# A change to a kernel

A Trainium2 kernel in raw Bass. Each change is traced through the code before it is run; then its result is given, and at the end why.

## The inputs

From the reference program:

~~~python
kernel_name = 'mk_seq_preln_d1_jaxref_r8_8eafc3'
~~~

The reference program's inputs, by name, type and shape:

~~~text
L0_attn_x: float32 [8, 512, 128]
L0_attn_in_proj_w: float32 [256, 128]
L0_attn_conv_w: float32 [128, 8]
L0_attn_conv_b: float32 [128]
L0_attn_x_proj_w: float32 [40, 128]
L0_attn_dt_proj_w: float32 [128, 8]
L0_attn_dt_proj_b: float32 [128]
L0_attn_A_log: float32 [128, 16]
L0_attn_D_param: float32 [128]
L0_attn_out_proj_w: float32 [128, 128]
L0_attn_ln1_g: float32 [128]
L0_attn_ln1_b: float32 [128]
L0_attn_ln2_g: float32 [128]
L0_attn_ln2_b: float32 [128]
L0_attn_w1: float32 [512, 128]
L0_attn_b1: float32 [512]
L0_attn_w2: float32 [128, 512]
L0_attn_b2: float32 [128]
L0_ffn_router_w: float32 [128, 8]
L0_ffn_w1: float32 [8, 128, 256]
L0_ffn_w2: float32 [8, 256, 128]
~~~

## The kernel

This version passes the check below.

~~~python
import concourse.bass as bass
from concourse import mybir
from contextlib import ExitStack
FP32 = mybir.dt.float32
FP32R = mybir.dt.float32r
BF16 = mybir.dt.bfloat16
ALU = mybir.AluOpType
ACT = mybir.ActivationFunctionType
AX = mybir.AxisListType
NB, T, D = 8, 512, 128
P = 128
NT = T // P
NS = 16
KC = 8
HF = 4
NE, FE = 8, 2
EPS_LN, EPS_TOP = 1e-5, 1e-9
BCP = 96
V_CONVB, V_DTB, V_D, V_G1, V_B1, V_G2, V_B2, V_FB, V_ALOG = 0, 1, 2, 3, 4, 5, 6, 7, 11
NV = V_ALOG + NS
R_DBX, R_H, R_HC = 2, 4, 8
FIRST_ROUND, FULL_FROM, FULL_TO, ROUNDS = -2, 4, NB - 2, NB + 3
NORMS, FRONT, SCAN, MIDDLE, EXPERT, TAIL = range(6)
def stages(i):
    out = []
    for b in (i + 2, i + 1, i, i - 1, i - 2, i - 3):
        if isinstance(b, int) and not 0 <= b < NB:
            b = None
        out.append(b)
    return out
def rounds(engine, body):
    for i in range(FIRST_ROUND, FULL_FROM):
        body(i)
    with engine.Fori(FULL_FROM, FULL_TO) as i:
        body(i)
    for i in range(FULL_TO, ROUNDS):
        body(i)
def mamba_moe(nc, x, vecs, in_wT, conv_rows, xbc_wT, xdt_w, dt_wT, out_wT, w1T, w2T, b2, router_w,
              moe_w1, moe_w2, identity, select, tie_limit, out):
    ctx = ExitStack()
    with ctx:
        def sb(name, shape, dt=FP32):
            return ctx.enter_context(nc.sbuf_tensor(name, shape, dt))
        def sem(name):
            return ctx.enter_context(nc.semaphore(name))
        vec = sb("vec", [P, NV])
        inw = sb("inw", [P, 2 * D])
        convw = sb("convw", [P, KC, D])
        xbcw = sb("xbcw", [P, BCP])
        xdtw = sb("xdtw", [8, D])
        dtw = sb("dtw", [8, D])
        deltaw = sb("deltaw", [P, D])
        outw = sb("outw", [P, D])
        f1w = sb("f1w", [P, HF * P])
        f2w = sb("f2w", [P, HF, D])
        b2row = sb("b2row", [1, D])
        ones = sb("ones", [1, P])
        rw = sb("rw", [P, NE])
        rwp = [sb(f"rwp{k}", [P, NE], FP32R) for k in range(2)]
        m1wp = [sb(f"m1wp{k}", [P, NE, FE * P], FP32R) for k in range(2)]
        m2w = sb("m2w", [P, NE, FE, D])
        ident = sb("ident", [P, P])
        sel = sb("sel", [BCP, 2 * NS], BF16)
        tie = sb("tie", [P, NE * NE])
        expA = sb("expA", [P, NS])
        negA = sb("negA", [P, NS])
        neghalf = sb("neghalf", [P, NT])
        xs = sb("xs", [P, NB * T])
        xa = sb("xa", [P, 4 * T])
        xc = sb("xc", [P, 2 * T])
        zs = sb("zs", [P, 2 * T])
        delta = sb("delta", [P, 2 * T])
        u = sb("u", [P, 2 * T])
        bc = sb("bc", [BCP, 2 * T], BF16)
        cw = sb("cw", [P, NB * NT * NE])
        stat = [sb(f"stat{k}", [P, NT, 6]) for k in range(4)]
        mv = [sb(f"mv{k}", [P, NT, 2]) for k in range(4)]
        vare = [sb(f"vare{k}", [P, NT]) for k in range(4)]
        rstd = [sb(f"rstd{k}", [P, NT]) for k in range(4)]
        xn1 = sb("xn1", [P, T])
        xnT = sb("xnT", [P, KC - 1 + T])
        resid = sb("resid", [BCP, T])
        midp = sb("midp", [BCP, T], BF16)
        reld = sb("reld", [P, T])
        expd = sb("expd", [P, T])
        onepd = sb("onepd", [P, T])
        lnd = sb("lnd", [P, T])
        dA = sb("dA", [P, NS, T])
        dBx = sb("dBx", [P, R_DBX, T])
        hs = sb("hs", [P, R_H, T])
        cs = sb("cs", [P, R_H, T])
        hC = sb("hC", [P, R_HC, T])
        quad = sb("quad", [P, 2, T])
        ysum = sb("ysum", [P, T])
        x1 = sb("x1", [P, T])
        xn2 = sb("xn2", [P, T])
        x2T = sb("x2T", [P, T])
        hid = sb("hid", [P, HF, T])
        x3T = [sb(f"x3T{k}", [P, T], FP32R) for k in range(2)]
        rmax = sb("rmax", [P, NT])
        rlog = sb("rlog", [P, NT, NE])
        rexp = sb("rexp", [P, NT, NE])
        rsum = sb("rsum", [P, NT])
        rinv = sb("rinv", [P, NT])
        prob = sb("prob", [P, NT, NE])
        pdif = sb("pdif", [P, NT, NE, NE])
        pbef = sb("pbef", [P, NT, NE * NE])
        rank = sb("rank", [P, NT, NE])
        topp = sb("topp", [P, NT, NE])
        tsum = sb("tsum", [P, NT])
        tsafe = sb("tsafe", [P, NT])
        tinv = sb("tinv", [P, NT])
        hm = sb("hm", [P, 2 * FE, T])
        ym = sb("ym", [P, 2, T])
        convb = ym[:, :, :].rearrange("p a (k e) -> p (a k) e", e=D)
        m1w = hid[:, :, :].rearrange("p k (e f) -> p (k e) f", f=FE * P)
        def bank(name):
            return ctx.enter_context(nc.psum_tensor(name, [P, T], FP32))
        pBC = [bank(f"pBC{k}") for k in range(3)]
        pG = [bank("pG0"), bank("pG1")]
        pH = [bank("pH0"), bank("pH1")]
        pO = bank("pO")
        w_loaded, x0_loaded, xr_loaded, wb_loaded = sem("w_loaded"), sem("x0_loaded"), sem("xr_loaded"), sem("wb_loaded")
        consts_set, expA_done, negA_done, convw_done = sem("consts_set"), sem("expA_done"), sem("negA_done"), sem("convw_done")
        deltaw_mm, deltaw_done = sem("deltaw_mm"), sem("deltaw_done")
        stats_done = [sem(f"stats_done{k}") for k in range(4)]
        mv_done = [sem(f"mv_done{k}") for k in range(4)]
        vare_done = [sem(f"vare_done{k}") for k in range(4)]
        rstd_done = [sem(f"rstd_done{k}") for k in range(4)]
        norm_done = [sem(f"norm_done{k}") for k in range(4)]
        t1_mm, xnT_done, conv_mm, xc_done = sem("t1_mm"), sem("xnT_done"), sem("conv_mm"), sem("xc_done")
        z_mm, zs_done, bc_mm, bchi_done = sem("z_mm"), sem("zs_done"), sem("bc_mm"), sem("bchi_done")
        resid_done, midp_done, bc_done = sem("resid_done"), sem("midp_done"), sem("bc_done")
        delta_mm, delta_read, expd_done, lnd_done = sem("delta_mm"), sem("delta_read"), sem("expd_done"), sem("lnd_done")
        onepd_done, limit_done, g_done, glim_done, relu_e_done, delta_done, u_done = (
            sem("onepd_done"), sem("limit_done"), sem("g_done"), sem("glim_done"), sem("relu_e_done"),
            sem("delta_done"), sem("u_done"))
        B_mm, C_mm, cs_done, dA_done, dBx_done = sem("B_mm"), sem("C_mm"), sem("cs_done"), sem("dA_done"), sem("dBx_done")
        scan_done, hC_done, quad_done, quarter_done, ysum_done = (
            sem("scan_done"), sem("hC_done"), sem("quad_done"), sem("quarter_done"), sem("ysum_done"))
        yg_done, out_mm, x1_done, xx_done = sem("yg_done"), sem("out_mm"), sem("x1_done"), sem("xx_done")
        t2_mm, x2T_done, hid_mm, hid_done, ffn_mm, res_done = (
            sem("t2_mm"), sem("x2T_done"), sem("hid_mm"), sem("hid_done"), sem("ffn_mm"), sem("res_done"))
        t3_mm, x3hi_done, x3T_done = sem("t3_mm"), sem("x3hi_done"), sem("x3T_done")
        m1w_split, rw_split = sem("m1w_split"), sem("rw_split")
        router_mm, rlog_done, rexp_done, rchain, cw_done = (
            sem("router_mm"), sem("rlog_done"), sem("rexp_done"), sem("rchain"), sem("cw_done"))
        ehid_mm, silu_done, eout_mm, ym_done, acc_done = (
            sem("ehid_mm"), sem("silu_done"), sem("eout_mm"), sem("ym_done"), sem("acc_done"))
        stored = sem("stored")
        parted = {e.engine: sem(f"parted{k}") for k, e in enumerate((nc.scalar, nc.vector, nc.gpsimd))}
        def of(t, b, n=T):
            places = t.shape[1] // n
            return t[:, bass.ds((b if places == NB else b % places) * n, n)]
        def tok(ap, j):
            return ap[:, j * D:(j + 1) * D]
        def apart(engine):
            engine.sem_inc(parted[engine.engine], 1)
        def B_bank(n):
            return pBC[2 * n % 3 if n < NS - 1 else 2]
        def C_bank(n):
            return pBC[(2 * n + 1) % 3 if n != NS - 2 else 0]
        def state_at(st, m):
            return (st[SCAN], m) if m < NS else (st[FRONT], m - NS)
        FRONT_LOADS = 9
        BACK_LOADS = 7
        block = ctx.enter_context(nc.Block())
        xv = x.rearrange("b (j p) d -> p b j d", p=P)
        ov = out.rearrange("b (j p) d -> p b j d", p=P)
        xs4 = xs[:, :].rearrange("p (b j d) -> p b j d", b=NB, j=NT)
        @block.sync
        def _(sp):
            sp.dma_start(xs4[:, 0], xv[:, 0]).then_inc(x0_loaded, 16)
            sp.dma_start(vec[:, :], vecs).then_inc(w_loaded, 16)
            sp.dma_start(ident[:, :], identity).then_inc(w_loaded, 16)
            sp.dma_start(inw[:, :], in_wT).then_inc(w_loaded, 16)
            sp.dma_start(convb, conv_rows.unsqueeze(0).broadcast_to([P, KC, D])).then_inc(w_loaded, 16)
            sp.dma_start(xbcw[:, :], xbc_wT).then_inc(w_loaded, 16)
            sp.dma_start(xdtw[:, :], xdt_w).then_inc(w_loaded, 16)
            sp.dma_start(dtw[:, :], dt_wT).then_inc(w_loaded, 16)
            sp.dma_start(sel[:, :], select).then_inc(w_loaded, 16)
            sp.dma_start(tie[:, :], tie_limit).then_inc(w_loaded, 16)
            sp.dma_start(xs4[:, 1:NB], xv[:, 1:NB]).then_inc(xr_loaded, 16)
            sp.dma_start(outw[:, :], out_wT).then_inc(wb_loaded, 16)
            sp.dma_start(f1w[:, :], w1T).then_inc(wb_loaded, 16)
            sp.dma_start(f2w[:, :, :], w2T).then_inc(wb_loaded, 16)
            sp.dma_start(b2row[:, :], b2).then_inc(wb_loaded, 16)
            sp.dma_start(rw[:, :], router_w).then_inc(wb_loaded, 16)
            sp.dma_start(m1w, moe_w1).then_inc(wb_loaded, 16)
            sp.dma_start(m2w[:, :, :, :], moe_w2).then_inc(wb_loaded, 16)
            with sp.Fori(0, NB) as b:
                sp.wait_ge(acc_done, b * NE + NE)
                sp.dma_start(ov[:, bass.ds(b, 1)], xs4[:, bass.ds(b, 1)]).then_inc(stored, 16)
            sp.wait_ge(stored, 16 * NB)
        HIDDEN_AT = [2, 4, 6, 8, 10, 12, 14, 16]
        SILU_AT = [3, 5, 7, 9, 11, 13, 15, 17]
        OUT_AT = [5, 7, 9, 11, 13, 15, 17, 19]
        WEIGH_AT = [6, 8, 10, 12, 14, 16, 18, 20]
        CONV_AT = (14, 14, 15, 15, 16, 16, 17, 18)
        FFN_AT = (12, 12, 13, 13)
        BANK = dict(t1=0, conv=0, bc=0, delta=0, h1=0, h3=0, t3=1, router=1, out=1, z=1, t2=1, h0=1, h2=1, ffn=1)
        def experts_at(slots, n, st):
            for e, slot in enumerate(slots):
                if slot < NS and slot == n and st[EXPERT] is not None:
                    yield st[EXPERT], e
                if slot >= NS and slot - NS == n and st[TAIL] is not None:
                    yield st[TAIL], e
        @block.tensor
        def _(pe):
            turns = [("t3", (1,), EXPERT, 1, x3T_done, 1, 1), ("out", (2,), MIDDLE, 1, x1_done, 1, 1),
                     ("delta", (3,), FRONT, 0, delta_read, 1, 1), ("z", (3,), FRONT, 1, zs_done, 1, 1),
                     ("router", (4,), EXPERT, 1, rlog_done, 1, 1), ("bc", (5,), FRONT, 0, resid_done, 1, 1),
                     ("t2", (6,), MIDDLE, 1, x2T_done, 1, 1), ("h0", (7,), MIDDLE, 1, hid_done, HF, 1),
                     ("h1", (8,), MIDDLE, 0, hid_done, HF, 2), ("h2", (9,), MIDDLE, 1, hid_done, HF, 3),
                     ("h3", (10,), MIDDLE, 0, hid_done, HF, 4), ("t1", (11,), NORMS, 0, xnT_done, 1, 1),
                     ("ffn", FFN_AT, MIDDLE, 1, res_done, 1, 1), ("conv", CONV_AT, NORMS, 0, xc_done, 1, 1)]
            assert [(t[0], t[3]) for t in turns if t[3] != BANK[t[0]]] == []
            def wait_bank(i, k):
                for back in range(1, 2 * len(turns)):
                    j = k - back
                    r = i if j >= 0 else i - 1
                    if isinstance(r, int) and r < FIRST_ROUND:
                        return
                    _, _, stage, at, read, per, nth = turns[j % len(turns)]
                    b = stages(r)[stage]
                    if at == turns[k][3] and b is not None:
                        pe.wait_ge(read, b * per + nth)
                        return
            def transpose4(dst, src, done):
                for j in range(NT):
                    last = nc.tensor.transpose(tok(dst, j), tok(src, j), ident[:, :])
                last.then_inc(done, 1)
            pe.wait_ge(w_loaded, 16 * FRONT_LOADS)
            nc.tensor.matmul(pG[0][:, 0:D], xdtw[:, :], dtw[:, :], start=True, stop=True).then_inc(deltaw_mm, 1)
            pe.wait_ge(deltaw_done, 1)
            def product(name, b, part):
                pg = pG[BANK[name]]
                if name == "router":
                    pe.wait_ge(x3T_done, b + 1)
                    if isinstance(b, int) and b == 0:
                        pe.wait_ge(rw_split, 2)
                    for j in range(NT):
                        for k, (a, w) in enumerate(((0, 0), (0, 1), (1, 0))):
                            last = nc.tensor.matmul(pg[:, j * NE:(j + 1) * NE], x3T[a][:, j * P:(j + 1) * P],
                                                    rwp[w][:, :], start=(k == 0), stop=(k == 2))
                    last.then_inc(router_mm, 1)
                elif name == "out":
                    pe.wait_ge(yg_done, b + 1)
                    for j in range(NT):
                        last = nc.tensor.matmul(tok(pg, j), ysum[:, j * P:(j + 1) * P], outw[:, :], start=True, stop=True)
                    last.then_inc(out_mm, 1)
                elif name == "t1":
                    pe.wait_ge(norm_done[1], b + 1)
                    transpose4(pg, xn1, t1_mm)
                elif name == "t2":
                    pe.wait_ge(norm_done[2], b + 1)
                    transpose4(pg, xn2, t2_mm)
                elif name == "t3":
                    pe.wait_ge(norm_done[3], b + 1)
                    transpose4(pg, xn2, t3_mm)
                elif name == "conv":
                    if part == 0:
                        pe.wait_ge(xnT_done, b + 1)
                        if isinstance(b, int) and b == 0:
                            pe.wait_ge(convw_done, 1)
                    last = nc.tensor.matmul(pg[:, :], convw[:, part, :], xnT[:, part:part + T],
                                            start=(part == 0), stop=(part == KC - 1))
                    if part == KC - 1:
                        last.then_inc(conv_mm, 1)
                elif name == "z":
                    nc.tensor.matmul(pg[:, :], inw[:, D:2 * D], xnT[:, KC - 1:], start=True, stop=True).then_inc(z_mm, 1)
                elif name == "bc":
                    nc.tensor.matmul(pg[0:BCP, :], xbcw[:, :], of(xc, b), start=True, stop=True).then_inc(bc_mm, 1)
                elif name == "delta":
                    pe.wait_ge(xc_done, b + 1)
                    nc.tensor.matmul(pg[:, :], deltaw[:, :], of(xc, b), start=True, stop=True).then_inc(delta_mm, 1)
                elif name == "ffn":
                    if part == 0:
                        pe.wait_ge(hid_done, HF * b + HF)
                    for k in range(HF):
                        nc.tensor.matmul(tok(pg, part), hid[:, k, part * P:(part + 1) * P], f2w[:, k, :],
                                         start=(k == 0), stop=False)
                    last = nc.tensor.matmul(tok(pg, part), ones[:, :], b2row[:, :], start=False, stop=True)
                    if part == NT - 1:
                        last.then_inc(ffn_mm, 1)
                else:
                    k = int(name[1])
                    if k == 0:
                        pe.wait_ge(x2T_done, b + 1)
                    nc.tensor.matmul(pg[:, :], f1w[:, k * P:(k + 1) * P], x2T[:, :], start=True, stop=True).then_inc(hid_mm, 1)
            def broadcast(row, bank, b, done):
                nc.tensor.matmul(bank[:, :], sel[:, row:row + 1].broadcast_to([BCP, P]), of(bc, b), start=True, stop=True).then_inc(done, 1)
            def broadcast_B(b, n):
                later = not isinstance(b, int) or b >= 1
                if n == 0:
                    pe.wait_ge(bc_done, 2 * b + 2)
                    if later:
                        pe.wait_ge(cs_done, b * NS - 1)
                elif n == 1:
                    if later:
                        pe.wait_ge(dBx_done, b * NS)
                elif n == NS - 1:
                    pe.wait_ge(dBx_done, b * NS + n - 1)
                else:
                    pe.wait_ge(cs_done, b * NS + n - 1)
                broadcast(n, B_bank(n), b, B_mm)
            def broadcast_C(b, n):
                if n == 0:
                    if not isinstance(b, int) or b >= 1:
                        pe.wait_ge(cs_done, b * NS)
                elif n == NS - 2:
                    pe.wait_ge(cs_done, b * NS + n)
                else:
                    pe.wait_ge(dBx_done, b * NS + n)
                broadcast(NS + n, C_bank(n), b, C_mm)
            def expert_hidden(b, e):
                if e == 0:
                    pe.wait_ge(x3T_done, b + 1)
                    if isinstance(b, int) and b == 0:
                        pe.wait_ge(m1w_split, 2)
                for f in range(FE):
                    if not isinstance(b, int) or b * NE + e >= 1:
                        pe.wait_ge(silu_done, b * NE * FE + e * FE + f - 1)
                    for k, (w, a) in enumerate(((0, 0), (1, 0), (0, 1))):
                        last = nc.tensor.matmul(pH[f][:, :], m1wp[w][:, e, f * P:(f + 1) * P], x3T[a][:, :],
                                                start=(k == 0), stop=(k == 2))
                    last.then_inc(ehid_mm, 1)
            def expert_out(b, e):
                pe.wait_ge(silu_done, b * NE * FE + e * FE + 2)
                if not isinstance(b, int) or b * NE + e >= 1:
                    pe.wait_ge(ym_done, b * NE + e)
                for j in range(NT):
                    for f in range(FE):
                        last = nc.tensor.matmul(tok(pO, j), hm[:, (e % 2) * FE + f, j * P:(j + 1) * P], m2w[:, e, f, :],
                                                start=(f == 0), stop=(f == FE - 1))
                last.then_inc(eout_mm, 1)
            def body(i):
                st = stages(i)
                if isinstance(i, int) and i == 1:
                    pe.wait_ge(wb_loaded, 16 * BACK_LOADS)
                for n in range(NS):
                    b, m = state_at(st, n + 1)
                    if b is not None:
                        broadcast_C(b, m)
                    b, m = state_at(st, n + 2)
                    if b is not None:
                        broadcast_B(b, m)
                    for k, (name, slots, stage, *_) in enumerate(turns):
                        for part, slot in enumerate(slots):
                            b = st[stage] if slot < NS else st[stage + 1]
                            if slot % NS == n and b is not None:
                                if part == 0:
                                    wait_bank(i, k)
                                product(name, b, part)
                    for b, e in experts_at(HIDDEN_AT, n, st):
                        expert_hidden(b, e)
                    for b, e in experts_at(OUT_AT, n, st):
                        expert_out(b, e)
            rounds(pe, body)
        @block.scalar
        def _(act):
            act.wait_ge(w_loaded, 16 * FRONT_LOADS)
            nc.scalar.activation(expA[:, :], vec[:, V_ALOG:V_ALOG + NS], ACT.Exp).then_inc(expA_done, 1)
            act.wait_ge(deltaw_mm, 1)
            nc.scalar.activation(deltaw[:, :], pG[0][:, 0:D], ACT.Copy).then_inc(deltaw_done, 1)
            DECAYS_BEFORE = {4: (10, 11, 12), 5: (13, 14, 15), 14: (18, 19, 20, 21, 22), 15: (23, 24, 25)}
            DECAYS_AFTER = {13: (16, 17)}
            def decay(b, n):
                if n == 0:
                    act.wait_ge(delta_done, b + 1)
                    if isinstance(b, int) and b == 0:
                        act.wait_ge(negA_done, 1)
                if not isinstance(b, int) or b >= 1:
                    act.wait_ge(scan_done, (b - 1) * NS + n + 1)
                apart(act)
                nc.scalar.activation(dA[:, n, :], of(delta, b), ACT.Exp,
                                     scale=negA[:, n:n + 1]).then_inc(dA_done, 1)
            def body(i):
                st = stages(i)
                norms, front, middle, expert = st[NORMS], st[FRONT], st[MIDDLE], st[EXPERT]
                for n in range(NS):
                    b, m = state_at(st, n + 1)
                    if b is not None:
                        act.wait_ge(C_mm, b * NS + m + 1)
                        if not isinstance(b, int) or NS * b + m >= R_H:
                            act.wait_ge(hC_done, b * NS + m - R_H + 1)
                        nc.scalar.activation(cs[:, m % R_H, :], C_bank(m)[:, :], ACT.Copy).then_inc(cs_done, 1)
                    if norms is not None and n == 11:
                        act.wait_ge(t1_mm, norms + 1)
                        if isinstance(norms, int) and norms == 0:
                            act.wait_ge(consts_set, 1)
                        else:
                            act.wait_ge(z_mm, norms)
                            act.wait_ge(conv_mm, norms)
                        nc.scalar.activation(xnT[:, KC - 1:], pG[BANK["t1"]][:, :], ACT.Identity,
                                             scale=vec[:, V_G1:V_G1 + 1], bias=vec[:, V_B1:V_B1 + 1]).then_inc(xnT_done, 1)
                    if expert is not None and n == 1:
                        act.wait_ge(t3_mm, expert + 1)
                        if not isinstance(expert, int) or expert >= 1:
                            act.wait_ge(ehid_mm, expert * NE * FE)
                        nc.scalar.activation(x3T[0][:, :], pG[BANK["t3"]][:, :], ACT.Copy).then_inc(x3hi_done, 1)
                    if front is not None and n == 2:
                        act.wait_ge(conv_mm, front + 1)
                        if not isinstance(front, int) or front >= 2:
                            act.wait_ge(ysum_done, 4 * front - 7)
                            act.wait_ge(u_done, front - 1)
                            act.wait_ge(delta_mm, front - 1)
                            act.wait_ge(bc_mm, front - 1)
                        apart(act)
                        nc.scalar.activation(of(xc, front), pG[BANK["conv"]][:, :], ACT.Silu,
                                             bias=vec[:, V_CONVB:V_CONVB + 1]).then_inc(xc_done, 1)
                    if front is not None and n == 3:
                        act.wait_ge(z_mm, front + 1)
                        if not isinstance(front, int) or front >= 2:
                            act.wait_ge(yg_done, front - 1)
                        apart(act)
                        nc.scalar.activation(of(zs, front), pG[BANK["z"]][:, :], ACT.Silu).then_inc(zs_done, 1)
                    if front is not None and n == 6:
                        act.wait_ge(bc_mm, front + 1)
                        apart(act)
                        nc.scalar.activation(of(bc, front), pG[BANK["bc"]][0:BCP, :], ACT.Copy).then_inc(bchi_done, 1)
                    if front is not None and n == 3:
                        bias = vec[:, V_DTB:V_DTB + 1]
                        act.wait_ge(delta_mm, front + 1)
                        nc.scalar.activation(expd[:, :], pG[BANK["delta"]][:, :], ACT.Abs, bias=bias)
                        nc.scalar.activation(reld[:, :], pG[BANK["delta"]][:, :], ACT.Relu, bias=bias).then_inc(delta_read, 1)
                    if middle is not None and n == 6:
                        act.wait_ge(t2_mm, middle + 1)
                        nc.scalar.activation(x2T[:, :], pG[BANK["t2"]][:, :], ACT.Identity, scale=vec[:, V_G2:V_G2 + 1],
                                             bias=vec[:, V_B2:V_B2 + 1]).then_inc(x2T_done, 1)
                    if front is not None and n == 4:
                        act.wait_ge(delta_read, front + 1)
                        nc.scalar.activation(expd[:, :], expd[:, :], ACT.Exp, scale=-1.0).then_inc(expd_done, 1)
                    if front is not None and n == 8:
                        act.wait_ge(expd_done, front + 1)
                        nc.scalar.activation(lnd[:, :], expd[:, :], ACT.Ln, bias=1.0).then_inc(lnd_done, 1)
                    for m in DECAYS_BEFORE.get(n, ()):
                        b, m = state_at(st, m)
                        if b is not None:
                            decay(b, m)
                    if expert is not None and n == 5:
                        act.wait_ge(rlog_done, expert + 1)
                        nc.scalar.activation(rexp[:, :, :], rlog[:, :, :], ACT.Exp).then_inc(rexp_done, 1)
                    for b, e in experts_at(SILU_AT, n, st):
                        for f in range(FE):
                            act.wait_ge(ehid_mm, b * NE * FE + e * FE + f + 1)
                            if not isinstance(b, int) or b * NE + e >= 2:
                                act.wait_ge(eout_mm, b * NE + e - 1)
                            nc.scalar.activation(hm[:, (e % 2) * FE + f, :], pH[f][:, :], ACT.Silu).then_inc(silu_done, 1)
                    if middle is not None and 7 <= n < 7 + HF:
                        k = n - 7
                        act.wait_ge(hid_mm, middle * HF + k + 1)
                        if isinstance(middle, int) and middle == 0:
                            act.wait_ge(m1w_split, 2)
                        nc.scalar.activation(hid[:, k, :], pG[BANK[f"h{k}"]][:, :], ACT.Relu,
                                             bias=vec[:, V_FB + k:V_FB + k + 1]).then_inc(hid_done, 1)
                    if front is not None and n == 9:
                        act.wait_ge(resid_done, front + 1)
                        nc.scalar.activation(midp[64:96, :], resid[64:96, :], ACT.Copy).then_inc(midp_done, 1)
                        apart(act)
                        nc.scalar.activation(bc[32:64, bass.ds(front % 2 * T, T)], resid[32:64, :], ACT.Copy).then_inc(bc_done, 1)
                    for m in DECAYS_AFTER.get(n, ()):
                        b, m = state_at(st, m)
                        if b is not None:
                            decay(b, m)
            rounds(act, body)
        @block.vector
        def _(dve):
            nc.vector.memset(xnT[:, 0:KC - 1], 0.0)
            nc.vector.memset(ones[:, :], 1.0)
            nc.vector.memset(neghalf[:, :], -0.5).then_inc(consts_set, 1)
            def split(parts, whole, done):
                nc.vector.tensor_copy(parts[0], whole).then_inc(done, 1)
                dve.wait_ge(done, 1)
                nc.vector.tensor_tensor(parts[1], whole, parts[0].bitcast(FP32), ALU.subtract).then_inc(done, 1)
            def statistics(k, b, src):
                apart(dve)
                for j in range(NT):
                    last = nc.vector.bn_stats(stat[k][:, j, :], tok(src, j))
                last.then_inc(stats_done[k], 1)
                dve.wait_ge(stats_done[k], b + 1)
                apart(dve)
                for j in range(NT):
                    last = nc.vector.bn_aggr(mv[k][:, j, :], stat[k][:, j, :])
                last.then_inc(mv_done[k], 1)
            def normalise(k, b, dst, src):
                dve.wait_ge(rstd_done[k], b + 1)
                apart(dve)
                for j in range(NT):
                    last = nc.vector.tensor_scalar(tok(dst, j), tok(src, j), mv[k][:, j, 0:1], rstd[k][:, j:j + 1],
                                                   ALU.subtract, ALU.mult)
                last.then_inc(norm_done[k], 1)
            def drive(b, n):
                if n == 0:
                    dve.wait_ge(u_done, b + 1)
                dve.wait_ge(B_mm, b * NS + n + 1)
                if not isinstance(b, int) or NS * b + n >= R_DBX:
                    dve.wait_ge(scan_done, b * NS + n - R_DBX + 1)
                nc.vector.tensor_tensor(dBx[:, n % R_DBX, :], of(u, b), B_bank(n)[:, :], ALU.mult).then_inc(dBx_done, 1)
            SUM_AT = (7, 11, 13)
            def sum_states(b, q):
                a = 4 * q % R_HC
                dve.wait_ge(hC_done, b * NS + 4 * q + 4)
                if not isinstance(b, int) or 4 * b + q >= 1:
                    dve.wait_ge(ysum_done, 4 * b + q)
                nc.vector.tensor_tensor(quad[:, :, :], hC[:, a:a + 2, :], hC[:, a + 2:a + 4, :], ALU.add).then_inc(quad_done, 1)
                dve.wait_ge(quad_done, 4 * b + q + 1)
                nc.vector.tensor_tensor(quad[:, 0, :], quad[:, 0, :], quad[:, 1, :], ALU.add).then_inc(quarter_done, 1)
                dve.wait_ge(quarter_done, 4 * b + q + 1)
                if q == 0:
                    if not isinstance(b, int) or b >= 1:
                        dve.wait_ge(out_mm, b)
                    nc.vector.scalar_tensor_tensor(out=ysum[:, :], in0=of(xc, b), scalar=vec[:, V_D:V_D + 1],
                                                   in1=quad[:, 0, :], op0=ALU.mult, op1=ALU.add).then_inc(ysum_done, 1)
                else:
                    nc.vector.tensor_tensor(ysum[:, :], ysum[:, :], quad[:, 0, :],
                                            ALU.add).then_inc(ysum_done, 1)
            def router_head(b):
                dve.wait_ge(router_mm, b + 1)
                logits = pG[BANK["router"]][:, 0:NT * NE].rearrange("p (j e) -> p j e", j=NT)
                nc.vector.tensor_reduce(rmax[:, :], logits, AX.X, ALU.max).then_inc(rchain, 1)
                dve.wait_ge(rchain, R_CHAIN * b + 1)
                nc.vector.tensor_tensor(rlog[:, :, :], logits, rmax[:, :].unsqueeze(2).broadcast_to([P, NT, NE]),
                                        ALU.subtract).then_inc(rlog_done, 1)
            def router_tail(b):
                count = [1]
                def link(op):
                    count[0] += 1
                    op.then_inc(rchain, 1)
                    dve.wait_ge(rchain, R_CHAIN * b + count[0])
                def over_experts(t):
                    return t[:, :].unsqueeze(2).broadcast_to([P, NT, NE])
                dve.wait_ge(rexp_done, b + 1)
                link(nc.vector.tensor_reduce(rsum[:, :], rexp[:, :, :], AX.X, ALU.add))
                link(nc.vector.reciprocal(rinv[:, :], rsum[:, :]))
                link(nc.vector.tensor_tensor(prob[:, :, :], rexp[:, :, :], over_experts(rinv), ALU.mult))
                link(nc.vector.tensor_tensor(pdif[:, :, :, :], prob[:, :, :].unsqueeze(2).broadcast_to([P, NT, NE, NE]),
                                             prob[:, :, :].unsqueeze(3).broadcast_to([P, NT, NE, NE]), ALU.subtract))
                link(nc.vector.tensor_tensor(pbef[:, :, :], pdif[:, :, :, :].rearrange("p t e j -> p t (e j)"),
                                             tie[:, :].unsqueeze(1).broadcast_to([P, NT, NE * NE]), ALU.is_ge))
                link(nc.vector.tensor_reduce(rank[:, :, :], pbef[:, :, :].rearrange("p t (e j) -> p t e j", e=NE),
                                             AX.X, ALU.add))
                link(nc.vector.scalar_tensor_tensor(out=topp[:, :, :], in0=rank[:, :, :], scalar=2.0, in1=prob[:, :, :],
                                                    op0=ALU.is_lt, op1=ALU.mult))
                link(nc.vector.tensor_reduce(tsum[:, :], topp[:, :, :], AX.X, ALU.add))
                link(nc.vector.tensor_scalar(tsafe[:, :], tsum[:, :], EPS_TOP, None, ALU.max))
                link(nc.vector.reciprocal(tinv[:, :], tsafe[:, :]))
                assert count[0] == R_CHAIN
                nc.vector.tensor_tensor(of(cw, b, NT * NE).rearrange("p (j e) -> p j e", j=NT), topp[:, :, :],
                                        over_experts(tinv), ALU.mult).then_inc(cw_done, 1)
            def weigh(b, e):
                dve.wait_ge(eout_mm, b * NE + e + 1)
                if e == 0:
                    dve.wait_ge(cw_done, b + 1)
                if not isinstance(b, int) or b * NE + e >= 2:
                    dve.wait_ge(acc_done, b * NE + e - 1)
                w = of(cw, b, NT * NE).rearrange("p (j e) -> p j e", j=NT)[:, :, e:e + 1].broadcast_to([P, NT, D])
                nc.vector.tensor_tensor(ym[:, e % 2, :].rearrange("p (j d) -> p j d", j=NT),
                                        pO[:, :].rearrange("p (j d) -> p j d", j=NT), w, ALU.mult).then_inc(ym_done, 1)
            def body(i):
                st = stages(i)
                norms, front, scan, middle, expert = st[:TAIL]
                for n in range(NS):
                    b, m = state_at(st, n + 1)
                    if b is not None:
                        drive(b, m)
                    if scan is not None:
                        dve.wait_ge(dBx_done, scan * NS + n + 1)
                        dve.wait_ge(dA_done, scan * NS + n + 1)
                        if not isinstance(scan, int) or NS * scan + n >= R_H:
                            dve.wait_ge(hC_done, scan * NS + n - R_H + 1)
                        nc.vector.tensor_tensor_scan(hs[:, n % R_H, :], dA[:, n, :], dBx[:, n % R_DBX, :], 0.0,
                                                     ALU.mult, ALU.add).then_inc(scan_done, 1)
                    if n == 6 and expert is not None:
                        router_tail(expert)
                    for b, e in experts_at(WEIGH_AT, n, st):
                        weigh(b, e)
                    if n == 0 and middle is not None:
                        sum_states(middle, 3)
                    if n == 1 and expert is not None:
                        dve.wait_ge(x3hi_done, expert + 1)
                        nc.vector.tensor_tensor(x3T[1][:, :], pG[BANK["t3"]][:, :], x3T[0][:, :].bitcast(FP32),
                                                ALU.subtract).then_inc(x3T_done, 1)
                    if n == 2 and middle is not None:
                        dve.wait_ge(out_mm, middle + 1)
                        if not isinstance(middle, int) or middle >= 1:
                            dve.wait_ge(xx_done, middle)
                        nc.vector.tensor_tensor(x1[:, :], of(xa, middle), pG[BANK["out"]][:, :], ALU.add).then_inc(x1_done, 1)
                        dve.wait_ge(x1_done, middle + 1)
                        statistics(2, middle, x1)
                    if n == 4:
                        if middle is not None:
                            if not isinstance(middle, int) or middle >= 1:
                                dve.wait_ge(t3_mm, middle)
                            normalise(2, middle, xn2, x1)
                        if expert is not None:
                            router_head(expert)
                    if n == 7 and front is not None:
                        dve.wait_ge(bchi_done, front + 1)
                        nc.vector.tensor_tensor(resid[:, :], pG[BANK["bc"]][0:BCP, :], of(bc, front),
                                                ALU.subtract).then_inc(resid_done, 1)
                    if n == 8 and front is not None:
                        dve.wait_ge(expd_done, front + 1)
                        nc.vector.tensor_scalar(onepd[:, :], expd[:, :], 1.0, None, ALU.add).then_inc(onepd_done, 1)
                    if n == 11 and front is not None:
                        dve.wait_ge(midp_done, front + 1)
                        nc.vector.tensor_tensor(bc[64:96, bass.ds(front % 2 * T, T)], resid[64:96, :], midp[64:96, :],
                                                ALU.subtract).then_inc(bc_done, 1)
                    if n == 9 and front is not None:
                        dve.wait_ge(onepd_done, front + 1)
                        dve.wait_ge(lnd_done, front + 1)
                        nc.vector.scalar_tensor_tensor(out=lnd[:, :], in0=onepd[:, :], scalar=-1.0, in1=lnd[:, :],
                                                       op0=ALU.add, op1=ALU.subtract).then_inc(g_done, 1)
                        dve.wait_ge(g_done, front + 1)
                        dve.wait_ge(limit_done, front + 1)
                        nc.vector.scalar_tensor_tensor(out=lnd[:, :], in0=lnd[:, :], scalar=0.0, in1=of(u, front),
                                                       op0=ALU.max, op1=ALU.min).then_inc(glim_done, 1)
                    if n == 3 and norms is not None:
                        if isinstance(i, int) and i == FIRST_ROUND:
                            dve.wait_ge(x0_loaded, 16)
                        if isinstance(i, int) and i == FIRST_ROUND + 1:
                            dve.wait_ge(xr_loaded, 16)
                        statistics(0, norms, of(xs, norms))
                    if isinstance(i, int) and i == FIRST_ROUND + 1 and n == 6:
                        dve.wait_ge(expA_done, 1)
                        nc.vector.tensor_scalar(negA[:, :], expA[:, :], -1.0, None, ALU.mult).then_inc(negA_done, 1)
                        dve.wait_ge(wb_loaded, 16 * BACK_LOADS)
                        split([w[:, :] for w in rwp], rw[:, :], rw_split)
                        split([w[:, :, :] for w in m1wp], m1w, m1w_split)
                    if n == 5 and norms is not None:
                        normalise(0, norms, of(xa, norms), of(xs, norms))
                        dve.wait_ge(norm_done[0], norms + 1)
                        statistics(1, norms, of(xa, norms))
                    if n == 8 and norms is not None:
                        if not isinstance(norms, int) or norms >= 1:
                            dve.wait_ge(t1_mm, norms)
                        normalise(1, norms, xn1, of(xa, norms))
                    if n == 14 and middle is not None:
                        dve.wait_ge(ffn_mm, middle + 1)
                        dve.wait_ge(xx_done, middle + 1)
                        nc.vector.tensor_tensor(of(xs, middle), of(xs, middle), pG[BANK["ffn"]][:, :], ALU.add).then_inc(res_done, 1)
                        dve.wait_ge(res_done, middle + 1)
                        statistics(3, middle, of(xs, middle))
                    if scan is not None and n in SUM_AT:
                        sum_states(scan, SUM_AT.index(n))
                    if n == 15 and middle is not None:
                        dve.wait_ge(t2_mm, middle + 1)
                        normalise(3, middle, xn2, of(xs, middle))
            rounds(dve, body)
        @block.gpsimd
        def _(pool):
            pool.wait_ge(consts_set, 1)
            def inverse_deviation(k, b):
                pool.wait_ge(mv_done[k], b + 1)
                apart(pool)
                nc.gpsimd.tensor_scalar(vare[k][:, :], mv[k][:, :, 1], EPS_LN, 1.0, ALU.add, ALU.mult).then_inc(vare_done[k], 1)
                pool.wait_ge(vare_done[k], b + 1)
                nc.gpsimd.tensor_tensor(rstd[k][:, :], vare[k][:, :], neghalf[:, :], ALU.pow).then_inc(rstd_done[k], 1)
            def add_expert(b, e):
                pool.wait_ge(ym_done, b * NE + e + 1)
                if not isinstance(b, int) or b * NE + e >= 1:
                    pool.wait_ge(acc_done, b * NE + e)
                apart(pool)
                nc.gpsimd.tensor_tensor(of(xs, b), of(xs, b), ym[:, e % 2, :], ALU.add).then_inc(acc_done, 1)
            def body(i):
                st = stages(i)
                norms, front, scan, middle = st[NORMS], st[FRONT], st[SCAN], st[MIDDLE]
                for n in range(NS):
                    if scan is not None:
                        pool.wait_ge(scan_done, scan * NS + n + 1)
                        pool.wait_ge(cs_done, scan * NS + n + 1)
                        if not isinstance(scan, int) or NS * scan + n >= R_HC:
                            pool.wait_ge(quad_done, 4 * scan + n // 4 - 1)
                        nc.gpsimd.tensor_tensor(hC[:, n % R_HC, :], hs[:, n % R_H, :], cs[:, n % R_H, :],
                                                ALU.mult).then_inc(hC_done, 1)
                    if n == 0 and middle is not None:
                        pool.wait_ge(ysum_done, 4 * middle + 4)
                        apart(pool)
                        nc.gpsimd.tensor_tensor(ysum[:, :], ysum[:, :], of(zs, middle), ALU.mult).then_inc(yg_done, 1)
                    if n == 3 and middle is not None:
                        inverse_deviation(2, middle)
                    if n == 4 and middle is not None:
                        apart(pool)
                        nc.gpsimd.tensor_tensor(of(xs, middle), of(xs, middle), x1[:, :], ALU.add).then_inc(xx_done, 1)
                    if n == 4 and norms is not None:
                        inverse_deviation(0, norms)
                        if isinstance(i, int) and i == FIRST_ROUND:
                            pool.wait_ge(w_loaded, 16 * FRONT_LOADS)
                            nc.gpsimd.tensor_tensor(convw[:, :, :], inw[:, 0:D].unsqueeze(1).broadcast_to([P, KC, D]),
                                                    convb, ALU.mult).then_inc(convw_done, 1)
                    if n == 6 and norms is not None:
                        inverse_deviation(1, norms)
                    if n == 7 and front is not None:
                        pool.wait_ge(expd_done, front + 1)
                        apart(pool)
                        nc.gpsimd.tensor_tensor(of(u, front), expd[:, :], expd[:, :], ALU.mult).then_inc(limit_done, 1)
                        nc.gpsimd.tensor_tensor(reld[:, :], reld[:, :], expd[:, :], ALU.add).then_inc(relu_e_done, 1)
                    if n == 10 and front is not None:
                        pool.wait_ge(glim_done, front + 1)
                        pool.wait_ge(relu_e_done, front + 1)
                        apart(pool)
                        nc.gpsimd.tensor_tensor(of(delta, front), reld[:, :], lnd[:, :], ALU.subtract).then_inc(delta_done, 1)
                        pool.wait_ge(delta_done, front + 1)
                        apart(pool)
                        nc.gpsimd.tensor_tensor(of(u, front), of(delta, front), of(xc, front), ALU.mult).then_inc(u_done, 1)
                    if n == 14 and middle is not None:
                        inverse_deviation(3, middle)
                    for b, e in experts_at(WEIGH_AT, n, st):
                        add_expert(b, e)
            rounds(pool, body)
R_CHAIN = 11
def kernel(**inputs):
    import numpy as np
    import ml_dtypes
    import concourse.bacc as bacc
    from concourse.bass_utils import run_bass_kernel_spmd
    a = {k: np.asarray(v) for k, v in inputs.items()}
    g = lambda name: a["L0_attn_" + name]
    columns = [g("conv_b"), g("dt_proj_b"), g("D_param"), g("ln1_g"), g("ln1_b"), g("ln2_g"), g("ln2_b")]
    columns += list(g("b1").reshape(HF, P))
    xp = g("x_proj_w")
    arrays = dict(
        x=g("x"),
        vecs=np.concatenate([np.stack(columns, axis=1), g("A_log")], axis=1),
        in_wT=g("in_proj_w").T,
        conv_rows=g("conv_w").T,
        xbc_wT=np.concatenate([xp[8:40]] * 3, axis=0).T,
        xdt_w=xp[0:8],
        dt_wT=g("dt_proj_w").T,
        out_wT=g("out_proj_w").T,
        w1T=g("w1").T,
        w2T=g("w2").T.reshape(HF, P, D).transpose(1, 0, 2),
        b2=g("b2").reshape(1, D),
        router_w=a["L0_ffn_router_w"],
        moe_w1=a["L0_ffn_w1"].transpose(1, 0, 2),
        moe_w2=a["L0_ffn_w2"].reshape(NE, FE, P, D).transpose(2, 0, 1, 3),
        identity=np.eye(P, dtype=np.float32),
        select=(np.arange(BCP)[:, None] % 32 == np.arange(32)[None, :]).astype(ml_dtypes.bfloat16),
        tie_limit=np.broadcast_to(np.where(np.arange(NE)[None, :] < np.arange(NE)[:, None], np.float32(0),
                                           np.finfo(np.float32).tiny).reshape(1, NE * NE), (P, NE * NE)),
    )
    arrays = {k: np.ascontiguousarray(v) for k, v in arrays.items()}
    nc = bacc.Bacc("TRN2", target_bir_lowering=False, num_devices=1)
    args = [nc.dram_tensor(f"in_{k}", v.shape, mybir.dt.from_np(v.dtype), kind="ExternalInput").ap()
            for k, v in arrays.items()]
    out = nc.dram_tensor("out_0", (NB, T, D), FP32, kind="ExternalOutput").ap()
    mamba_moe(nc, *args, out)
    r = run_bass_kernel_spmd(nc, [{f"in_{k}": v for k, v in arrays.items()}], core_ids=[0])
    return r.results[0]["out_0"]
~~~

## The check

Each version is built for the chip and then run in the instruction-level simulator with its race detector on. The run must end, and the outputs must be finite and agree with the reference within bounds. A version can fail by a data race, a semaphore race, a deadlock, NaN or inf, wrong values, a read of memory that it has not written, or a refusal by the build. The simulator fills memory that was never written with NaN and refuses most reads of bytes that still belong to an earlier tile.

## Change 1, to the kernel above

~~~diff
--- before.py
+++ after.py
@@ -131,7 +131,7 @@
         t1_mm, xnT_done, conv_mm, xc_done = sem("t1_mm"), sem("xnT_done"), sem("conv_mm"), sem("xc_done")
         z_mm, zs_done, bc_mm, bchi_done = sem("z_mm"), sem("zs_done"), sem("bc_mm"), sem("bchi_done")
         resid_done, midp_done, bc_done = sem("resid_done"), sem("midp_done"), sem("bc_done")
-        delta_mm, delta_read, expd_done, lnd_done = sem("delta_mm"), sem("delta_read"), sem("expd_done"), sem("lnd_done")
+        delta_mm, abs_done, relu_done, expd_done, lnd_done = sem("delta_mm"), sem("abs_done"), sem("relu_done"), sem("expd_done"), sem("lnd_done")
         onepd_done, limit_done, g_done, glim_done, relu_e_done, delta_done, u_done = (
             sem("onepd_done"), sem("limit_done"), sem("g_done"), sem("glim_done"), sem("relu_e_done"),
             sem("delta_done"), sem("u_done"))
@@ -207,8 +207,8 @@
                     yield st[TAIL], e
         @block.tensor
         def _(pe):
-            turns = [("t3", (1,), EXPERT, 1, x3T_done, 1, 1), ("out", (2,), MIDDLE, 1, x1_done, 1, 1),
-                     ("delta", (3,), FRONT, 0, delta_read, 1, 1), ("z", (3,), FRONT, 1, zs_done, 1, 1),
+            turns = [("z", (0,), FRONT, 1, zs_done, 1, 1), ("t3", (1,), EXPERT, 1, x3T_done, 1, 1), ("out", (2,), MIDDLE, 1, x1_done, 1, 1),
+                     ("delta", (3,), FRONT, 0, relu_done, 1, 1),
                      ("router", (4,), EXPERT, 1, rlog_done, 1, 1), ("bc", (5,), FRONT, 0, resid_done, 1, 1),
                      ("t2", (6,), MIDDLE, 1, x2T_done, 1, 1), ("h0", (7,), MIDDLE, 1, hid_done, HF, 1),
                      ("h1", (8,), MIDDLE, 0, hid_done, HF, 2), ("h2", (9,), MIDDLE, 1, hid_done, HF, 3),
@@ -270,6 +270,7 @@
                 elif name == "z":
                     nc.tensor.matmul(pg[:, :], inw[:, D:2 * D], xnT[:, KC - 1:], start=True, stop=True).then_inc(z_mm, 1)
                 elif name == "bc":
+                    pe.wait_ge(abs_done, b + 1)
                     nc.tensor.matmul(pg[0:BCP, :], xbcw[:, :], of(xc, b), start=True, stop=True).then_inc(bc_mm, 1)
                 elif name == "delta":
                     pe.wait_ge(xc_done, b + 1)
@@ -363,7 +364,7 @@
             nc.scalar.activation(expA[:, :], vec[:, V_ALOG:V_ALOG + NS], ACT.Exp).then_inc(expA_done, 1)
             act.wait_ge(deltaw_mm, 1)
             nc.scalar.activation(deltaw[:, :], pG[0][:, 0:D], ACT.Copy).then_inc(deltaw_done, 1)
-            DECAYS_BEFORE = {4: (10, 11, 12), 5: (13, 14, 15), 14: (18, 19, 20, 21, 22), 15: (23, 24, 25)}
+            DECAYS_BEFORE = {4: (10, 11, 12), 5: (13,), 8: (14, 15), 14: (18, 19, 20, 21, 22), 15: (23, 24, 25)}
             DECAYS_AFTER = {13: (16, 17)}
             def decay(b, n):
                 if n == 0:
@@ -409,7 +410,7 @@
                         apart(act)
                         nc.scalar.activation(of(xc, front), pG[BANK["conv"]][:, :], ACT.Silu,
                                              bias=vec[:, V_CONVB:V_CONVB + 1]).then_inc(xc_done, 1)
-                    if front is not None and n == 3:
+                    if front is not None and n == 0:
                         act.wait_ge(z_mm, front + 1)
                         if not isinstance(front, int) or front >= 2:
                             act.wait_ge(yg_done, front - 1)
@@ -422,14 +423,13 @@
                     if front is not None and n == 3:
                         bias = vec[:, V_DTB:V_DTB + 1]
                         act.wait_ge(delta_mm, front + 1)
-                        nc.scalar.activation(expd[:, :], pG[BANK["delta"]][:, :], ACT.Abs, bias=bias)
-                        nc.scalar.activation(reld[:, :], pG[BANK["delta"]][:, :], ACT.Relu, bias=bias).then_inc(delta_read, 1)
+                        nc.scalar.activation(expd[:, :], pG[BANK["delta"]][:, :], ACT.Abs, bias=bias).then_inc(abs_done, 1)
                     if middle is not None and n == 6:
                         act.wait_ge(t2_mm, middle + 1)
                         nc.scalar.activation(x2T[:, :], pG[BANK["t2"]][:, :], ACT.Identity, scale=vec[:, V_G2:V_G2 + 1],
                                              bias=vec[:, V_B2:V_B2 + 1]).then_inc(x2T_done, 1)
                     if front is not None and n == 4:
-                        act.wait_ge(delta_read, front + 1)
+                        act.wait_ge(abs_done, front + 1)
                         nc.scalar.activation(expd[:, :], expd[:, :], ACT.Exp, scale=-1.0).then_inc(expd_done, 1)
                     if front is not None and n == 8:
                         act.wait_ge(expd_done, front + 1)
@@ -615,6 +615,12 @@
                         dve.wait_ge(limit_done, front + 1)
                         nc.vector.scalar_tensor_tensor(out=lnd[:, :], in0=lnd[:, :], scalar=0.0, in1=of(u, front),
                                                        op0=ALU.max, op1=ALU.min).then_inc(glim_done, 1)
+                    if n == 3 and front is not None:
+                        dve.wait_ge(delta_mm, front + 1)
+                        if not isinstance(front, int) or front >= 1:
+                            dve.wait_ge(delta_done, front)
+                        nc.vector.tensor_scalar(reld[:, :], pG[BANK["delta"]][:, :], vec[:, V_DTB:V_DTB + 1], 0.0,
+                                                ALU.add, ALU.max).then_inc(relu_done, 1)
                     if n == 3 and norms is not None:
                         if isinstance(i, int) and i == FIRST_ROUND:
                             dve.wait_ge(x0_loaded, 16)
@@ -692,6 +698,7 @@
                         inverse_deviation(1, norms)
                     if n == 7 and front is not None:
                         pool.wait_ge(expd_done, front + 1)
+                        pool.wait_ge(relu_done, front + 1)
                         apart(pool)
                         nc.gpsimd.tensor_tensor(of(u, front), expd[:, :], expd[:, :], ALU.mult).then_inc(limit_done, 1)
                         nc.gpsimd.tensor_tensor(reld[:, :], reld[:, :], expd[:, :], ALU.add).then_inc(relu_e_done, 1)
~~~

### Trace

1. The hunks.
- Semaphores: `delta_read` is replaced by `abs_done` and `relu_done`.
- `turns`: "z" moves from slot 3 to slot 0, first in the list, bank `pG[1]`; the release of "delta" (`pG[0]`) becomes `relu_done`.
- PE "bc": new `pe.wait_ge(abs_done, b + 1)` before the write of `pG[0]`.
- `DECAYS_BEFORE`: decays 14 and 15 move from slot 5 to slot 8 (`dA`, `scan_done`, `dA_done`).
- ACT: the Silu from `pG[1]` into `zs` moves from slot 3 to slot 0.
- ACT slot 3: the Abs increments `abs_done`; the Relu into `reld` is removed.
- ACT slot 4: the Exp waits on `abs_done`.
- DVE slot 3: new `tensor_scalar` from `pG[0]` into `reld`, waits `delta_mm`, `delta_done`, increments `relu_done`.
- Pool slot 7: new wait on `relu_done`.

2. Stages. In round i: norms = i+2, front = i+1, scan = i, middle = i-1, expert = i-2. Front 0 runs at i = -1, front 7 at i = 6. The `BANK` assert holds: z is 1, delta is 0.

3. `wait_bank` on bank 1 after the move. The order is z(0), t3(1), out(2), router(4), t2(6), h0(7), h2(9), ffn(12,13). For z, k = 0, so j is negative and r = i-1: the search passes conv (bank 0) and finds ffn with middle i-2, wait `res_done >= i-1`. At i = 2 this is `res_done >= 1`, set at DVE slot 14 of round 1. At i = -1, r = -2 has no bank-1 stage; j % 14 reaches z with `stages(-2)[FRONT]` = -1, None; no wait is needed. At i = 0 and 1 the search reaches z of the previous round: `zs_done >= 1`, then 2. t3 waits on z of the same round (`zs_done >= front+1`); at i = 7, front is None and it falls to ffn of round 6. In round 1, out (middle 0) skips t3 and waits `zs_done >= 3`. Router now follows out (`x1_done`). Each writer waits for the previous reader.

4. Is `xnT` ready for z at slot 0? z has no wait of its own. conv part 0 of the previous round, slot 14, waits `xnT_done >= b+1` on the PE queue ahead of z, so the ACT write is complete. The next write of `xnT`, ACT slot 11, keeps `z_mm >= norms`. z now lies between conv part 5 (slot 0, which follows z in list order) and part 4; the two use different banks, so the conv accumulation in `pG[0]` keeps its bits.

5. Can the slot-0 Silu deadlock? It waits `z_mm` and `yg_done >= front-1` = i. `yg_done` reaches i at Pool slot 0 of round i (middle i-1), after `ysum_done >= 4*middle+4` from DVE slot 0 `sum_states(middle, 3)`. DVE before that: `drive(i,1)` needs `B_mm` for state 1, issued at PE slot 15 of round i-1; the scan of state 0 needs `dA_done`, decay 16 at ACT slot 13 of round i-1. Pool's hC at slot 0 needs `cs_done` for state 0, ACT slot 15 of round i-1. `sum_states` needs `hC_done` of round i-1. None needs ACT after its slot-0 Silu. z on PE slot 0 follows `broadcast_C(1)` (`dBx_done >= 16i+1`, previous round) and `broadcast_B(2)` (`cs_done >= 16i+1`, previous round). The chain closes backward.

6. Decays 14 and 15 at slot 8. They wait `scan_done >= (b-1)*16+n+1`, from the previous round. The order of `dA_done` increments stays 10..13 (slots 4, 5), 14, 15 (slot 8), 16, 17 (slot 13), so counts still name states. The scans that use them are at DVE slots 14 and 15, and nothing in ACT slots up to 8 waits on those.

7. `reld`. The DVE write waits `delta_done >= front`, set by Pool's subtract that last read `reld` for front-1, which itself waited `relu_e_done`. For front 0 there is no earlier user. Pool's read at slot 7 waits `relu_done >= front+1`. The operands are legal: one PSUM tensor input, fp32 pointer scalar from SBUF, fp32 SBUF output. add then max with 0.0 equals Relu with bias. `vec` is ordered through `delta_mm`, since PE waited on `w_loaded`.

8. `expd`. The Exp at slot 4 waits for the Abs via `abs_done`. Write-after-read against front-1's readers: the slot-2 Silu waits `u_done >= front-1` only, but delta's matmul and earlier `decay(b,0)` at slot 13 of the previous round waits `delta_done >= b+1`, which follows `glim_done` and `relu_e_done`. That covers the readers.

9. Next writer of `pG[0]`. bc at slot 5: `wait_bank` finds delta, `relu_done >= front+1`, and the new line adds `abs_done >= b+1`. Both readers finish before the overwrite. For deadlock: the DVE op at slot 3 needs `delta_mm` from PE slot 3, which needs `xc_done` from ACT slot 2, and `drive(i,4)` before it needs `B_mm` from PE slot 2. No cycle.

10. The two readers of `pG[0]` against each other. ACT: `act.wait_ge(delta_mm, front + 1)` then `activation(expd, pG[BANK["delta"]][:, :], ACT.Abs, ...)`. DVE: `dve.wait_ge(delta_mm, front + 1)` then `tensor_scalar(reld, pG[BANK["delta"]][:, :], ...)`. Both cover all 128 partitions of one bank. Does anything order them? The DVE op does not wait on `abs_done`; the Abs does not wait on `relu_done`. Round -1, front 0, scan None: `state_at(st, 4)` gives scan None, so DVE has no drive; DVE's earlier instructions in round -1 are none before slot 3, and those of round -2 wait at most on `B_mm`-free items (`x0_loaded`, `rstd_done`, `norm_done`). So its only knowledge comes via `delta_mm`, which precedes the Abs. On ACT, the waits before the Abs are `z_mm`, `conv_mm`, `delta_mm`; PE's history up to delta holds no `relu_done`. Both are released by the same increment. The Trainium skill, "PSUM — Partial Sum Buffer", states that two engines on the same bank and quadrant at once raise `PSUM_COLLISION`, a ScalarE read against a VectorE read included, with wrong data for the readers. The other shared-bank reads of the kernel are ordered: `x3T[1]` waits `x3hi_done`, `resid` waits `bchi_done`. The new pair has no such wait, in round -1 and in every later round through front 7.

11. Weighing. Steps 3 to 9 close: no deadlock, no miscounted semaphore, no unwritten read, legal operands. Step 10 leaves two unordered accesses to `pG[0]` from ScalarE and VectorE, first at front 0. The remaining doubt is whether the detector reports a read against a read; the check lists PSUM bank conflicts as data races. The forecast is a failure by a bank conflict on `pG[0]` at slot 3 of round -1.

Verdict before the run: it fails with a data race (chance of passing: 14 in 100).

### Result

The version failed with a data race.

~~~text
PsumBankConflict: PSUM bank conflict (core 0): Activation READ(pG0) and the earlier DVE READ(pG0) both use PSUM bank 3, partitions 0-31, and nothing orders them: the earlier instruction is DVE instruction #28 and engine Activation is only synchronized with DVE instructions through #27.
Prior Instruction I-3825 : DVE TensorScalarPtr wait:S[delta_mm]>=1 out=[dt.float32@reld_set:[[512, 128], [1, 512]]] in=[dt.float32@pG0_set:[[512, 128], [1, 512]], dt.float32@vec_set+1:[[27, 128], [1, 1]], 0] op0=AluOpType.add reverse0=False op1=AluOpType.max reverse1=False apply_transpose=False is_tensor_scalar_addr=False is_scalar_tensor_tensor=False is_tensor_tensor_scan=False negate_second_output=False  update:S[relu_done]++1
Current Instruction I-2333 : ACT Activation wait:S[delta_mm]>=1 out=[dt.float32@expd_set:[[512, 128], [1, 512]]] in=[dt.float32@pG0_set:[[512, 128], [1, 512]], dt.float32@vec_set+1:[[27, 128], [1, 1]], 1, 0] func=ActivationFunctionType.Abs  update:S[abs_done]++1
~~~

## Trying a fix

Step 10 found this fault: ACT's Abs (I-2333) and DVE's TensorScalarPtr (I-3825, #28) both read `pG0` after `delta_mm` >= 1 with nothing between them. A repair that leaves the two reads on two engines in one bank must order the pair; a DVE wait on `abs_done`, like the `x3hi_done` and `bchi_done` waits, supplies that.

~~~diff
--- before.py
+++ after.py
@@ -620,4 +620,5 @@
                         if not isinstance(front, int) or front >= 1:
                             dve.wait_ge(delta_done, front)
+                        dve.wait_ge(abs_done, front + 1)
                         nc.vector.tensor_scalar(reld[:, :], pG[BANK["delta"]][:, :], vec[:, V_DTB:V_DTB + 1], 0.0,
                                                 ALU.add, ALU.max).then_inc(relu_done, 1)
~~~

Each block's Abs adds one to `abs_done`, so `front + 1` names the right one and the DVE read follows it. No cycle appears: ACT up to slot 3 needs only DVE work issued before this operation, and PE's delta matmul needs only `xc_done` from ACT slot 2. The next Abs follows through `relu_done`, `bc` and a later `delta_mm`. The remaining risk is a second fault from the moved z or decays, hidden because the run stopped early. Chance of passing: 88 in 100.

The patched version passed the check.

The run confirms that the order removes the conflict. It proves neither the moved z nor the moved decays alone, and the patched version was not run on a chip. The patch cures the fault and keeps the whole change. It gives up only the overlap of the two reads, and makes `pe.wait_ge(abs_done, b + 1)` redundant. By the code the Abs could instead wait for `relu_done`; that order was not run.

## Why change 1 failed

The Trainium skill, "PSUM — Partial Sum Buffer", gives the rule: two engines may not access one bank and quadrant at once, read against read included. In the original kernel the same Abs was safe because the Relu read also ran on ScalarE, so a single engine read the delta product. By that page a chip would be harmed too: overlapping reads raise `PSUM_COLLISION` and mostly return wrong data.

The trace in hindsight. Step 10 decided it, naming the pair the message reports. The result settles step 11's doubt: a read against a read is reported. The patched version's pass agrees with the no-deadlock finding of steps 3 to 9.

False steps, none affecting the outcome:
- Step 4: "z now lies between conv part 5 ... and part 4". Parts 4 and 5 both sit at slot 16, after z in list order; z lies between parts 3 and 4.
- Step 8: "waits `u_done >= front-1` only". That Silu also waits on `conv_mm`, `ysum_done`, `delta_mm` and `bc_mm`. Delta's matmul, named beside `decay(b,0)`, has no `delta_done` wait of its own.
- Step 10: "wait at most on ... (`x0_loaded`, `rstd_done`, `norm_done`)". Round -2 also waits on `stats_done`.
- Step 10: "the waits before the Abs are `z_mm`, `conv_mm`, `delta_mm`". ScalarE has also waited on `w_loaded`, `deltaw_mm`, `t1_mm` and `consts_set` by then; none of them follows the new VectorE read.
- Step 11: "the check lists PSUM bank conflicts as data races". The check as printed names a data race but does not mention PSUM bank conflicts; only the result shows that one counts as a data race.

The failing version's conflict in later rounds follows from the code but was not run.

To carry over. When one of two reads of a PSUM bank moves between ScalarE and VectorE and both touch the same quadrant, check that something orders them: one reader's wait on the other's completion semaphore, or a chain of waits that leads back to it. A shared wait on the producing matmul does not order them.
